# A change to a kernel

A Trainium2 kernel in raw Bass. Each change is traced through the code before it is run; then its result is given, and at the end why.

## The inputs

From the reference program:

~~~python
kernel_name = 'mk_lm_tower_d1_tok_ids256_r4_63e016'
~~~

The reference program's inputs, by name, type and shape:

~~~text
x: int32 [8, 512]
L0_tok_E0: float32 [25000, 75]
L0_tok_E1: float32 [25000, 75]
L0_tok_W0: float32 [75, 64]
L0_tok_b0: float32 [64]
L0_tok_W1: float32 [75, 64]
L0_tok_b1: float32 [64]
L0_tok_Wa: float32 [64, 1]
L0_tok_ba: float32 [1]
L0_attn_Q: float32 [8, 32, 64]
L0_attn_K: float32 [8, 32, 64]
L0_attn_VO: float32 [8, 64, 64]
L0_ffn_W1: float32 [64, 256]
L0_ffn_b1: float32 [256]
L0_ffn_Wg: float32 [256, 8]
L0_ffn_bg: float32 [8]
L0_ffn_Wd: float32 [8, 256, 64]
L0_ffn_bd: float32 [8, 64]
~~~

## The kernel

This version passes the check below.

~~~python
from contextlib import ExitStack
import numpy as np
import concourse.bass as bass
from concourse import mybir
FP32 = mybir.dt.float32
FP32R = mybir.dt.float32r
INT32 = mybir.dt.int32
ALU = mybir.AluOpType
ACT = mybir.ActivationFunctionType
AX = mybir.AxisListType
B, T, C = 8, 512, 64
VOCAB, EMB = 25000, 75
H, R = 8, 32
HID, NE = 256, 8
P = 128
J = T // P
HG = P // R
G = H // HG
M = HID // P
NT = H * J
GT = HG * J
LEAD = NT - 8
S_BANKS, ST_BANKS, P_BUFS = 3, 2, 4
EPS = 1e-5
EXP_LN = "natural_log_exp_and_others"
SHARED = [("ctx_t", -1), ("q1", 1), ("k1", 1), ("x2_t", -1), ("hid0", -1), ("hid1", -1), ("row1", 0), ("gate", -1),
          ("y0", -1), ("y1", -1), ("y2", -1), ("y3", -1), ("v1a", 1), ("v1b", 1),
          ("e0_t", 2), ("e1_t", 2), ("proj", 2), ("proj_t", 2), ("row0", 1), ("x_t", 2),
          ("q0", 2), ("k0", 2), ("v0a", 2), ("v0b", 2)]
POS = {name: n for n, (name, _) in enumerate(SHARED)}
LINKS = {"alpha": 9, "ln1": 7, "ln2": 7, "h1": 1, "row": 4, "gate": 7}
def real(b):
    return not isinstance(b, int) or 0 <= b < B
def at_least(eng, sem, value):
    if not isinstance(value, int) or value > 0:
        eng.wait_ge(sem, value)
def lm_tower(nc, tokens, emb, W0, b0, W1, b1, Wa, ba, QT, KT, VOT, fW1, fb1, Wg, bg, WdT, bd, out):
    ctx = ExitStack()
    with ctx:
        def sb(name, shape, dt=FP32):
            return ctx.enter_context(nc.sbuf_tensor(name, shape, dt))
        def pb(name):
            return ctx.enter_context(nc.psum_tensor(name, [P, 512], FP32))
        def sem(name):
            return ctx.enter_context(nc.semaphore(name))
        ident = sb("ident", [P, P])
        emb_w = sb("emb_w", [EMB, 2, C])
        emb_b = sb("emb_b", [P, 1])
        wa = sb("wa", [P, C])
        ba_s = sb("ba_s", [P, 1])
        w_raw = sb("w_raw", [P, 256 + 256 + 512 + 256])
        w_hi = sb("w_hi", [P, 1280], FP32R)
        w_lo = sb("w_lo", [P, 1280], FP32R)
        QO, KO, VO_, FO = 0, 256, 512, 1024
        fb1_s = sb("fb1_s", [P, M])
        wg = sb("wg", [P, M, NE])
        bg_s = sb("bg_s", [P, NE])
        wd = sb("wd", [P, M, NE * C])
        bd_s = sb("bd_s", [P, NE * C])
        rank = sb("rank", [P, NE])
        half = sb("half", [P, J])
        idx = sb("idx", [P, J], INT32)
        rows = sb("rows", [P, J, 2 * EMB])
        rows_t = sb("rows_t", [EMB, 2, T])
        proj = sb("proj", [P, T])
        lw = sb("lw", [P, J * 2, C])
        logit = sb("logit", [P, J, 2])
        lmax = sb("lmax", [P, J])
        alpha = sb("alpha", [P, J, 2])
        lsum = sb("lsum", [P, J])
        h_now = sb("h_now", [P, J, C])
        h_all = sb("h_all", [P, B, J * C])
        mean = [sb(f"mean{n}", [P, J]) for n in range(2)]
        cent = [sb(f"cent{n}", [P, J, C]) for n in range(2)]
        sq = [sb(f"sq{n}", [P, J, C]) for n in range(2)]
        var = [sb(f"var{n}", [P, J]) for n in range(2)]
        rstd = [sb(f"rstd{n}", [P, J]) for n in range(2)]
        xs = [sb(f"xs{n}", [P, J, 2 * C], FP32R) for n in range(2)]
        xt = [sb(f"xt{n}", [P, T], FP32R) for n in range(2)]
        raw_q = [sb(f"raw_q{g}", [P, 2, T], FP32R) for g in range(G)]
        raw_k = [sb(f"raw_k{g}", [P, 2, T], FP32R) for g in range(G)]
        raw_v = [sb(f"raw_v{g}", [P, J, HG * C]) for g in range(G)]
        full_q = sb("full_q", [P, T])
        qst = sb("qst", [3 * R + 2, H, T], FP32R)
        kst = sb("kst", [3 * R + 2, H, T], FP32R)
        val = sb("val", [P, H, J, C])
        neg_max = sb("neg_max", [P, NT])
        den = sb("den", [P, NT])
        ln_den = sb("ln_den", [P, NT])
        shift = sb("shift", [P, J, HG])
        shift_s = sb("shift_s", [P, J, 2, HG], FP32R)
        shift_t = sb("shift_t", [2 * HG, T], FP32R)
        prob = sb("prob", [P, P_BUFS, T])
        ctx_s = sb("ctx_s", [P, T])
        h1 = sb("h1", [P, J, C])
        hid = sb("hid", [P, M, T])
        gl = sb("gl", [P, J, NE])
        gmax = sb("gmax", [P, J])
        gd = sb("gd", [P, J, NE])
        ge = sb("ge", [P, J, NE])
        gsum = sb("gsum", [P, J])
        gp = sb("gp", [P, J])
        geq = sb("geq", [P, J, NE])
        gtop = sb("gtop", [P, J])
        coef = sb("coef", [P, J, NE])
        yb = sb("yb", [P, 2, NE, C])
        yc = sb("yc", [P, NE, C])
        res = sb("res", [P, J, C])
        s_ps = [pb(f"s_ps{n}") for n in range(S_BANKS)]
        st_ps = [pb(f"st_ps{n}") for n in range(ST_BANKS)]
        ctx_ps = pb("ctx_ps")
        sh_ps = [pb(f"sh_ps{n}") for n in range(2)]
        def bank(name):
            return sh_ps[POS[name] % 2]
        w_loaded, w_split, const_ready = sem("w_loaded"), sem("w_split"), sem("const_ready")
        idx_loaded, rows_loaded, rows_free = sem("idx_loaded"), sem("rows_loaded"), sem("rows_free")
        filled = {name: sem(f"filled_{name}") for name, _ in SHARED}
        emptied = {name: sem(f"emptied_{name}") for name, _ in SHARED}
        alpha_in, alpha_exp = sem("alpha_in"), sem("alpha_exp")
        var_ready = [sem(f"var_ready{n}") for n in range(2)]
        rstd_ready = [sem(f"rstd_ready{n}") for n in range(2)]
        xs_ready = [sem(f"xs_ready{n}") for n in range(2)]
        stacked = [sem(f"stacked{h}") for h in range(H)]
        v_stored = [sem(f"v_stored{h}") for h in range(H)]
        s_done, max_done, s_exp = sem("s_done"), sem("max_done"), sem("s_exp")
        ln_done, shift_ready = sem("ln_done"), sem("shift_ready")
        shift_stored = [sem(f"shift_stored{g}") for g in range(G)]
        st_done, p_done, pv_done = sem("st_done"), sem("p_done"), sem("pv_done")
        ctx_read = sem("ctx_read")
        gate_in, gate_exp, coef_ready = sem("gate_in"), sem("gate_exp"), sem("coef_ready")
        y_used, res_ready, out_stored = sem("y_used"), sem("res_ready"), sem("out_stored")
        pool_step = sem("pool_step")
        pool_turn, sync_turn = sem("pool_turn"), sem("sync_turn")
        link_sem = {name: sem(f"link_{name}") for name in LINKS}
        STACK = 6 * 16
        block = ctx.enter_context(nc.Block())
        def s_tile(i, t):
            return (i, t + LEAD) if t < NT - LEAD else (i + 1, t + LEAD - NT)
        def lagged(i, t):
            return s_tile(i, t - 1) if t else (i, LEAD - 1)
        def wait_sync(sp, sema, value):
            at_least(sp, sema, value)
            if not isinstance(value, int):
                sp.sem_inc(sync_turn, 1)
        def load_idx(sp, b):
            wait_sync(sp, rows_loaded, 16 * J * b)
            sp.dma_start(idx[:, :], tokens[b, :].rearrange("(p j) -> p j", j=J)).then_inc(idx_loaded, 16)
        def stack_head(sp, b, h):
            g, r = h // HG, (h % HG) * R
            wait_sync(sp, emptied[f"q{g}"], b + 1)
            wait_sync(sp, emptied[f"k{g}"], b + 1)
            wait_sync(sp, st_done, NT * (b - 1) + J * (h + 1))
            for dst, src, parts in ((qst, raw_q, (0, 1, 0)), (kst, raw_k, (0, 0, 1))):
                for slot, part in enumerate(parts):
                    sp.dma_start(dst[slot * R:(slot + 1) * R, h, :].bitcast(FP32), src[g][r:r + R, part, :].bitcast(FP32)).then_inc(stacked[h], 16)
        def store_shift(sp, b, g):
            wait_sync(sp, emptied[f"row{g}"], b + 1)
            for part in range(2):
                sp.dma_start(qst[3 * R + part:3 * R + part + 1, g * HG:(g + 1) * HG, :].bitcast(FP32),
                             shift_t[part * HG:(part + 1) * HG, :].bitcast(FP32)).then_inc(shift_stored[g], 16)
        def store_out(sp, b):
            wait_sync(sp, res_ready, J * (b + 1))
            sp.dma_start(out[b, :, :].rearrange("(p j) c -> p (j c)", j=J), res[:, :, :].rearrange("p j c -> p (j c)")).then_inc(out_stored, 16)
        def sync_body(sp, i):
            for t in range(NT):
                if t % J == J - 1 and real(i + 1):
                    stack_head(sp, i + 1, t // J)
                if t == 12 and real(i):
                    store_shift(sp, i, 1)
                if t == 0 and real(i + 2):
                    load_idx(sp, i + 2)
                if t == 21 and real(i - 1):
                    store_out(sp, i - 1)
                if t == 28 and real(i + 1):
                    store_shift(sp, i + 1, 0)
        @block.sync
        def _(sp):
            sp.sem_inc(out_stored, 16)
            for half_ in range(2):
                p = slice(half_ * C, (half_ + 1) * C)
                for off, src in ((QO, QT), (KO, KT), (VO_, VOT), (FO, fW1)):
                    sp.dma_start(w_raw[p, off:off + src.shape[1]], src).then_inc(w_loaded, 16)
            sp.dma_start(emb_w[:, 0, :], W0).then_inc(w_loaded, 16)
            sp.dma_start(emb_w[:, 1, :], W1).then_inc(w_loaded, 16)
            sp.dma_start(emb_b[0:C, :], b0).then_inc(w_loaded, 16)
            sp.dma_start(emb_b[C:P, :], b1).then_inc(w_loaded, 16)
            sp.dma_start(wa[:, :], Wa.to_broadcast([P, C])).then_inc(w_loaded, 16)
            sp.dma_start(ba_s[:, :], ba.to_broadcast([P, 1])).then_inc(w_loaded, 16)
            sp.dma_start(fb1_s[:, :], fb1).then_inc(w_loaded, 16)
            sp.dma_start(wg[:, :, :], Wg.rearrange("(m p) e -> p m e", p=P)).then_inc(w_loaded, 16)
            sp.dma_start(bg_s[:, :], bg.to_broadcast([P, NE])).then_inc(w_loaded, 16)
            sp.dma_start(wd[:, :, :], WdT.rearrange("(m p) f -> p m f", p=P)).then_inc(w_loaded, 16)
            sp.dma_start(bd_s[:, :], bd.to_broadcast([P, NE * C])).then_inc(w_loaded, 16)
            for i in (-2, -1, 0):
                sync_body(sp, i)
            with sp.Fori(1, B - 2) as i:
                sync_body(sp, i)
            for i in (B - 2, B - 1, B):
                sync_body(sp, i)
            sp.wait_ge(out_stored, 16 * (B + 1))
        W_ALL = 16 * (8 + 11)
        def gather(pool, b):
            at_least(pool, idx_loaded, 16 * (b + 1))
            at_least(pool, filled["e1_t"], b)
            pool.sem_inc(pool_turn, 1)
            for j in range(J):
                nc.gpsimd.indirect_dma_start(out=rows[:, j, :], out_offset=None, in_=emb,
                                             in_offset=bass.IndirectOffsetOnAxis(ap=idx[:, j:j + 1], axis=0)
                                             ).then_inc(rows_loaded, 16)
        def inverse_std(pool, b, n):
            at_least(pool, var_ready[n], b + 1)
            nc.gpsimd.tensor_tensor(rstd[n][:, :], var[n][:, :], half[:, :], ALU.pow).then_inc(rstd_ready[n], 1)
        def mix(pool, b, j):
            at_least(pool, emptied[f"y{j}"], b + 1)
            at_least(pool, coef_ready, b + 1)
            k = 4 * (J * b + j)
            if j:
                at_least(pool, res_ready, J * b + j)
            nc.gpsimd.tensor_tensor(yc[:, :, :], yb[:, j % 2, :, :], coef[:, j, :].unsqueeze(2).to_broadcast([P, NE, C]),
                                    ALU.mult).then_inc(pool_step, 1)
            pool.wait_ge(pool_step, k + 1)
            nc.gpsimd.tensor_tensor(yc[:, 0:4, :], yc[:, 0:4, :], yc[:, 4:8, :], ALU.add).then_inc(pool_step, 1)
            pool.wait_ge(pool_step, k + 2)
            nc.gpsimd.tensor_tensor(yc[:, 0:2, :], yc[:, 0:2, :], yc[:, 2:4, :], ALU.add).then_inc(pool_step, 1)
            pool.wait_ge(pool_step, k + 3)
            nc.gpsimd.tensor_tensor(yc[:, 0, :], yc[:, 0, :], yc[:, 1, :], ALU.add).then_inc(pool_step, 1)
            pool.wait_ge(pool_step, k + 4)
            nc.gpsimd.tensor_tensor(res[:, j, :], yc[:, 0, :], h1[:, j, :], ALU.add).then_inc(res_ready, 1)
        def store_v(pool, b, h):
            g = h // HG
            at_least(pool, emptied[f"v{g}a"], b + 1)
            at_least(pool, emptied[f"v{g}b"], b + 1)
            at_least(pool, pv_done, NT // 2 * (b - 1) + J // 2 * (h + 1))
            pool.sem_inc(pool_turn, 1)
            c0 = (h % HG) * C
            nc.gpsimd.tensor_copy(val[:, h, :, :], raw_v[g][:, :, c0:c0 + C]).then_inc(v_stored[h], 1)
        def pool_body(pool, i):
            for t in range(NT):
                if t == 0 and real(i + 2):
                    gather(pool, i + 2)
                if t == 2 and real(i):
                    store_v(pool, i, H - 1)
                if t == 4 and real(i - 1):
                    inverse_std(pool, i - 1, 1)
                if t % J == 2 and t >= 6 and real(i + 1):
                    store_v(pool, i + 1, t // J - 1)
                if 13 <= t < 13 + J and real(i - 1):
                    mix(pool, i - 1, t - 13)
                if t == 24 and real(i + 2):
                    inverse_std(pool, i + 2, 0)
        @block.gpsimd
        def _(pool):
            nc.gpsimd.memset(ident[:, :], 0.0).then_inc(const_ready, 1)
            pool.wait_ge(const_ready, 1)
            nc.gpsimd.affine_select(out=ident[:, :], in_=ident[:, :], compare_op=ALU.not_equal, fill=1.0, base=0,
                                    pattern=[[-1, P]], channel_multiplier=1).then_inc(const_ready, 1)
            nc.gpsimd.iota(rank[:, :], pattern=[[-1, NE]], base=NE, channel_multiplier=0,
                           allow_small_or_imprecise_dtypes=True).then_inc(const_ready, 1)
            nc.gpsimd.memset(half[:, :], -0.5).then_inc(const_ready, 1)
            pool.wait_ge(const_ready, 4)
            nc.gpsimd.memset(kst[3 * R:3 * R + 2, :, :].bitcast(FP32), 1.0).then_inc(const_ready, 1)
            pool.wait_ge(const_ready, 5)
            for i in (-2, -1, 0):
                pool_body(pool, i)
            with pool.Fori(1, B - 2) as i:
                pool_body(pool, i)
            for i in (B - 2, B - 1, B):
                pool_body(pool, i)
        def exp_scores(act, b, n):
            at_least(act, max_done, NT * b + n + 1)
            ps = s_ps[n % S_BANKS]
            nc.scalar.activation(ps[:, :], ps[:, :], ACT.Exp, bias=neg_max[:, n:n + 1], scale=-1.0,
                                 accum_out=den[:, n:n + 1]).then_inc(s_exp, 1)
        def exp_probs(act, b, n):
            at_least(act, st_done, NT * b + n + 1)
            at_least(act, pv_done, NT // 2 * b + n // 2 - 1)
            nc.scalar.activation(prob[:, n % P_BUFS, :], st_ps[n % ST_BANKS][:, :], ACT.Exp, scale=-1.0).then_inc(p_done, 1)
        def log_sum(act, b, g):
            at_least(act, s_exp, NT * b + GT * (g + 1))
            nc.scalar.activation(ln_den[:, GT * g:GT * (g + 1)], den[:, GT * g:GT * (g + 1)], ACT.Ln).then_inc(ln_done, 1)
        def alpha_weights(act, b):
            at_least(act, alpha_in, b + 1)
            nc.scalar.activation(alpha[:, :, :], logit[:, :, :], ACT.Exp).then_inc(alpha_exp, 1)
        def gate_weights(act, b):
            at_least(act, gate_in, b + 1)
            nc.scalar.activation(ge[:, :, :], gd[:, :, :], ACT.Exp).then_inc(gate_exp, 1)
        def gelu(act, b, m):
            at_least(act, filled[f"hid{m}"], b + 1)
            nc.scalar.activation(hid[:, m, :], bank(f"hid{m}")[:, :], ACT.Gelu, bias=fb1_s[:, m:m + 1]).then_inc(emptied[f"hid{m}"], 1)
        def act_body(act, i):
            for t in range(NT):
                b, n = lagged(i, t)
                if real(b):
                    exp_scores(act, b, n)
                if real(i):
                    exp_probs(act, i, t)
                if t == 9 and real(i):
                    log_sum(act, i, 1)
                if t == 10 and real(i - 1):
                    for m in range(M):
                        gelu(act, i - 1, m)
                    act.preload_act_table_set(EXP_LN)
                if t == 13 and real(i - 1):
                    gate_weights(act, i - 1)
                if t == 24 and real(i + 2):
                    alpha_weights(act, i + 2)
                if t == 25 and real(i + 1):
                    log_sum(act, i + 1, 0)
        @block.scalar
        def _(act):
            act.preload_act_table_set(EXP_LN)
            act.wait_ge(w_loaded, W_ALL)
            for i in (-2, -1, 0):
                act_body(act, i)
            with act.Fori(1, B - 2) as i:
                act_body(act, i)
            for i in (B - 2, B - 1, B):
                act_body(act, i)
        def links(dve, name, b):
            count = [0]
            def link(ins):
                count[0] += 1
                ins.then_inc(link_sem[name], 1)
                dve.wait_ge(link_sem[name], LINKS[name] * b + count[0])
                assert count[0] <= LINKS[name]
            return link
        V = nc.vector
        def wide(small, n):
            return small.unsqueeze(2).to_broadcast([P, J, n])
        def row_max(dve, b, n):
            at_least(dve, s_done, NT * b + n + 1)
            V.tensor_reduce(neg_max[:, n:n + 1], s_ps[n % S_BANKS][:, :], AX.X, ALU.min).then_inc(max_done, 1)
        def rows_out(dve, b):
            for n in range(2):
                at_least(dve, filled[f"e{n}_t"], b + 1)
                V.tensor_copy(rows_t[:, n, :], bank(f"e{n}_t")[0:EMB, :]).then_inc(emptied[f"e{n}_t"], 1)
        def proj_out(dve, b):
            at_least(dve, filled["proj"], b + 1)
            V.tensor_scalar(proj[:, :], bank("proj")[:, :], emb_b[:, 0:1], None, ALU.add).then_inc(emptied["proj"], 1)
        def mix_embeddings(dve, b):
            link = links(dve, "alpha", b)
            at_least(dve, filled["proj_t"], b + 1)
            ps = bank("proj_t")[:, :].rearrange("p (k c) -> p k c", c=C)
            lflat = logit[:, :, :].rearrange("p j n -> p (j n)")
            link(V.tensor_tensor(lw[:, :, :], ps, wa[:, :].unsqueeze(1).to_broadcast([P, 2 * J, C]), ALU.mult))
            link(V.tensor_reduce(lflat, lw[:, :, :], AX.X, ALU.add))
            link(V.tensor_scalar(lflat, lflat, ba_s[:, 0:1], None, ALU.add))
            link(V.tensor_reduce(lmax[:, :], logit[:, :, :], AX.X, ALU.max))
            V.tensor_tensor(logit[:, :, :], logit[:, :, :], wide(lmax[:, :], 2), ALU.subtract).then_inc(alpha_in, 1)
            at_least(dve, alpha_exp, b + 1)
            link(V.tensor_reduce(lsum[:, :], alpha[:, :, :], AX.X, ALU.add))
            link(V.reciprocal(lsum[:, :], lsum[:, :]))
            link(V.tensor_tensor(alpha[:, :, :], alpha[:, :, :], wide(lsum[:, :], 2), ALU.mult))
            aflat = alpha[:, :, :].rearrange("p j n -> p (j n)").unsqueeze(2).to_broadcast([P, 2 * J, C])
            V.tensor_tensor(lw[:, :, :], ps, aflat, ALU.mult).then_inc(emptied["proj_t"], 1)
            at_least(dve, emptied["proj_t"], b + 1)
            w4 = lw[:, :, :].rearrange("p (j n) c -> p j n c", n=2)
            h_b = h_all[:, b, :].rearrange("p (j c) -> p j c", c=C)
            link(V.tensor_tensor(h_b, w4[:, :, 0, :], w4[:, :, 1, :], ALU.add))
            link(V.tensor_tensor(h_now[:, :, :], w4[:, :, 0, :], w4[:, :, 1, :], ALU.add))
            layer_norm(dve, b, 0, h_now[:, :, :])
        def layer_norm(dve, b, n, x):
            link = links(dve, f"ln{n + 1}", b)
            link(V.tensor_reduce(mean[n][:, :], x, AX.X, ALU.add))
            link(V.tensor_scalar(mean[n][:, :], mean[n][:, :], 1.0 / C, None, ALU.mult))
            link(V.tensor_tensor(cent[n][:, :, :], x, wide(mean[n][:, :], C), ALU.subtract))
            link(V.tensor_tensor(sq[n][:, :, :], cent[n][:, :, :], cent[n][:, :, :], ALU.mult))
            link(V.tensor_reduce(var[n][:, :], sq[n][:, :, :], AX.X, ALU.add))
            V.tensor_scalar(var[n][:, :], var[n][:, :], 1.0 / C, EPS, ALU.mult, ALU.add).then_inc(var_ready[n], 1)
            at_least(dve, rstd_ready[n], b + 1)
            link(V.tensor_tensor(sq[n][:, :, :], cent[n][:, :, :], wide(rstd[n][:, :], C), ALU.mult))
            link(V.tensor_copy(xs[n][:, :, 0:C], sq[n][:, :, :]))
            V.tensor_tensor(xs[n][:, :, C:2 * C], sq[n][:, :, :], xs[n][:, :, 0:C].bitcast(FP32), ALU.subtract).then_inc(xs_ready[n], 1)
        def x_out(dve, b, n):
            name = ("x_t", "x2_t")[n]
            at_least(dve, filled[name], b + 1)
            V.tensor_copy(xt[n][:, :], bank(name)[:, :]).then_inc(emptied[name], 1)
        def split_qk(dve, b, g, which):
            name = f"{which}{g}"
            raw, scale = (raw_q, -1.0 / C ** 0.5) if which == "q" else (raw_k, 1.0)
            at_least(dve, filled[name], b + 1)
            if which == "q":
                for h in range(g * HG, (g + 1) * HG):
                    at_least(dve, stacked[h], STACK * b)
            ps = bank(name)[:, :]
            V.tensor_scalar(raw[g][:, 0, :], ps, scale, None, ALU.mult).then_inc(emptied[name + "_hi"], 1)
            dve.wait_ge(emptied[name + "_hi"], b + 1)
            V.scalar_tensor_tensor(raw[g][:, 1, :], ps, scale, raw[g][:, 0, :].bitcast(FP32), ALU.mult, ALU.subtract).then_inc(emptied[name], 1)
        for which in "qk":
            for g in range(G):
                emptied[f"{which}{g}_hi"] = sem(f"high_{which}{g}")
        def v_out(dve, b, g, part):
            name = f"v{g}" + "ab"[part]
            at_least(dve, filled[name], b + 1)
            if part == 0:
                for h in range(g * HG, (g + 1) * HG):
                    at_least(dve, v_stored[h], b)
            V.tensor_copy(raw_v[g][:, 2 * part:2 * part + 2, :].rearrange("p j c -> p (j c)"), bank(name)[:, :]).then_inc(emptied[name], 1)
        def shift_parts(dve, b, g):
            at_least(dve, ln_done, G * b + g + 1)
            cols = slice(GT * g, GT * (g + 1))
            ld = ln_den[:, cols].rearrange("p (h j) -> p j h", j=J)
            nm = neg_max[:, cols].rearrange("p (h j) -> p j h", j=J)
            V.tensor_tensor(shift[:, :, :], ld, nm, ALU.subtract).then_inc(link_sem["row"], 1)
            dve.wait_ge(link_sem["row"], 4 * b + 2 * g + 1)
            V.tensor_copy(shift_s[:, :, 0, :], shift[:, :, :]).then_inc(link_sem["row"], 1)
            dve.wait_ge(link_sem["row"], 4 * b + 2 * g + 2)
            V.tensor_tensor(shift_s[:, :, 1, :], shift[:, :, :], shift_s[:, :, 0, :].bitcast(FP32), ALU.subtract).then_inc(shift_ready, 1)
        def shift_out(dve, b, g):
            at_least(dve, filled[f"row{g}"], b + 1)
            if g == 0:
                at_least(dve, shift_stored[1], 32 * b)
            else:
                at_least(dve, shift_stored[0], 32 * (b + 1))
            V.tensor_copy(shift_t[:, :], bank(f"row{g}")[0:2 * HG, :]).then_inc(emptied[f"row{g}"], 1)
        def ctx_out(dve, b):
            at_least(dve, pv_done, NT // 2 * (b + 1))
            V.tensor_copy(ctx_s[:, :], ctx_ps[:, :]).then_inc(ctx_read, 1)
        def add_attention(dve, b):
            link = links(dve, "h1", b)
            at_least(dve, filled["ctx_t"], b + 1)
            ps = bank("ctx_t")[:, :].rearrange("p (j c) -> p j c", j=J)
            h_b = h_all[:, b, :].rearrange("p (j c) -> p j c", c=C)
            dve.wait_ge(out_stored, 16 * (b + 1))
            link(V.tensor_tensor(h1[:, :, :], ps[:, :, 0:C], h_b, ALU.add))
            V.tensor_tensor(h1[:, :, :], ps[:, :, C:2 * C], h1[:, :, :], ALU.add).then_inc(emptied["ctx_t"], 1)
            at_least(dve, emptied["ctx_t"], b + 1)
            layer_norm(dve, b, 1, h1[:, :, :])
        def route(dve, b):
            link = links(dve, "gate", b)
            at_least(dve, filled["gate"], b + 1)
            ps = bank("gate")[:, 0:J * NE].rearrange("p (j e) -> p j e", e=NE)
            V.tensor_tensor(gl[:, :, :], ps, bg_s[:, :].unsqueeze(1).to_broadcast([P, J, NE]), ALU.add).then_inc(emptied["gate"], 1)
            at_least(dve, emptied["gate"], b + 1)
            link(V.tensor_reduce(gmax[:, :], gl[:, :, :], AX.X, ALU.max))
            V.tensor_tensor(gd[:, :, :], gl[:, :, :], wide(gmax[:, :], NE), ALU.subtract).then_inc(gate_in, 1)
            at_least(dve, gate_in, b + 1)
            link(V.tensor_scalar(geq[:, :, :], gd[:, :, :], 0.0, None, ALU.is_ge))
            link(V.tensor_tensor(geq[:, :, :], geq[:, :, :], rank[:, :].unsqueeze(1).to_broadcast([P, J, NE]), ALU.mult))
            link(V.tensor_reduce(gtop[:, :], geq[:, :, :], AX.X, ALU.max))
            link(V.tensor_tensor(geq[:, :, :], geq[:, :, :], wide(gtop[:, :], NE), ALU.is_equal))
            at_least(dve, gate_exp, b + 1)
            link(V.tensor_reduce(gsum[:, :], ge[:, :, :], AX.X, ALU.add))
            link(V.reciprocal(gp[:, :], gsum[:, :]))
            V.tensor_tensor(coef[:, :, :], geq[:, :, :], wide(gp[:, :], NE), ALU.mult).then_inc(coef_ready, 1)
        def y_out(dve, b, j):
            at_least(dve, filled[f"y{j}"], b + 1)
            if j >= 2:
                at_least(dve, res_ready, J * b + j - 1)
            V.tensor_tensor(yb[:, j % 2, :, :].rearrange("p e c -> p (e c)"), bank(f"y{j}")[:, :], bd_s[:, :], ALU.add).then_inc(emptied[f"y{j}"], 1)
        def vector_body(dve, i):
            for t in range(NT):
                b, n = s_tile(i, t)
                if real(b):
                    row_max(dve, b, n)
                if real(i - 1):
                    if t == 1:
                        ctx_out(dve, i - 1)
                    if t == 4:
                        add_attention(dve, i - 1)
                    if t == 8:
                        x_out(dve, i - 1, 1)
                    if t == 12:
                        route(dve, i - 1)
                    if 13 <= t < 13 + J:
                        y_out(dve, i - 1, t - 13)
                if real(i):
                    if t == 10:
                        shift_parts(dve, i, 1)
                    if t == 11:
                        shift_out(dve, i, 1)
                if real(i + 1):
                    if t == 6:
                        split_qk(dve, i + 1, 1, "q")
                    if t == 7:
                        split_qk(dve, i + 1, 1, "k")
                    if t in (17, 18):
                        v_out(dve, i + 1, 1, t - 17)
                    if t == 26:
                        shift_parts(dve, i + 1, 0)
                    if t == 27:
                        shift_out(dve, i + 1, 0)
                if real(i + 2):
                    if t == 20:
                        rows_out(dve, i + 2)
                    if t == 22:
                        proj_out(dve, i + 2)
                    if t == 24:
                        mix_embeddings(dve, i + 2)
                    if t == 28:
                        x_out(dve, i + 2, 0)
                    if t == 29:
                        split_qk(dve, i + 2, 0, "q")
                    if t == 30:
                        split_qk(dve, i + 2, 0, "k")
                    if t == 31:
                        v_out(dve, i + 2, 0, 0)
                        v_out(dve, i + 2, 0, 1)
        @block.vector
        def _(dve):
            dve.wait_ge(w_loaded, W_ALL)
            V.tensor_copy(w_hi[:, :], w_raw[:, :]).then_inc(w_split, 1)
            dve.wait_ge(w_split, 1)
            V.tensor_tensor(w_lo[:, :], w_raw[:, :], w_hi[:, :].bitcast(FP32), ALU.subtract).then_inc(w_split, 1)
            dve.wait_ge(const_ready, 5)
            for i in (-2, -1, 0):
                vector_body(dve, i)
            with dve.Fori(1, B - 2) as i:
                vector_body(dve, i)
            for i in (B - 2, B - 1, B):
                vector_body(dve, i)
        PE = nc.tensor
        def claim(pe, i, name):
            at = POS[name] - 2
            body = i
            for _ in range(3 * len(SHARED)):
                if at < 0:
                    at += len(SHARED)
                    body = body - 1
                prev, rel = SHARED[at]
                if isinstance(body + rel, int) and body + rel < 0 and body < -3:
                    return
                if real(body + rel):
                    at_least(pe, emptied[prev], body + rel + 1)
                    return
                at -= 2
        def scores(pe, b, n):
            h, c = divmod(n, J)
            if c == 0:
                pe.wait_ge(stacked[h], STACK * (b + 1))
            if n < S_BANKS:
                last = max(m for m in range(NT) if m % S_BANKS == n)
                at_least(pe, s_exp, NT * (b - 1) + last + 1)
            else:
                at_least(pe, s_exp, NT * b + n - S_BANKS + 1)
            PE.matmul(s_ps[n % S_BANKS][:, :], qst[0:3 * R, h, c * P:(c + 1) * P], kst[0:3 * R, h, :],
                      start=True, stop=True).then_inc(s_done, 1)
        def scores_t(pe, b, n):
            h, c = divmod(n, J)
            if n % GT == 0:
                pe.wait_ge(shift_stored[n // GT], 32 * (b + 1))
            at_least(pe, p_done, NT * b + n - ST_BANKS + 1)
            PE.matmul(st_ps[n % ST_BANKS][:, :], kst[:, h, c * P:(c + 1) * P], qst[:, h, :],
                      start=True, stop=True).then_inc(st_done, 1)
        def context(pe, b, pair):
            h, c = divmod(2 * pair, J)
            if c == 0:
                pe.wait_ge(v_stored[h], b + 1)
            if pair == 0:
                at_least(pe, ctx_read, b)
            pe.wait_ge(p_done, NT * b + 2 * pair + 2)
            for d in range(2):
                last = PE.matmul(ctx_ps[d * C:(d + 1) * C, :], val[:, h, c + d, :], prob[:, (2 * pair + d) % P_BUFS, :],
                                 start=(pair == 0), stop=(pair == NT // 2 - 1))
            last.then_inc(pv_done, 1)
        def transposes(pe, i, name, pieces, rows_):
            claim(pe, i, name)
            for j, piece in enumerate(pieces):
                last = PE.transpose(bank(name)[0:rows_, j * P:(j + 1) * P], piece, ident[:, :])
            last.then_inc(filled[name], 1)
        def embed_t(pe, i, b):
            at_least(pe, rows_loaded, 16 * J * (b + 1))
            for n in range(2):
                transposes(pe, i, f"e{n}_t", [rows[:, j, n * EMB:(n + 1) * EMB] for j in range(J)], EMB)
        def embed_proj(pe, i, b):
            claim(pe, i, "proj")
            for n in range(2):
                at_least(pe, emptied[f"e{n}_t"], b + 1)
                last = PE.matmul(bank("proj")[n * C:(n + 1) * C, :], emb_w[:, n, :], rows_t[:, n, :], start=True, stop=True)
            last.then_inc(filled["proj"], 1)
        def two_pass(out_ap, parts, moving, off=None):
            PE.matmul(out_ap, parts[0], moving, start=True, stop=False)
            return PE.matmul(out_ap, parts[1], moving, start=False, stop=True)
        def project_qk(pe, i, b, g, which):
            name = f"{which}{g}"
            claim(pe, i, name)
            at_least(pe, emptied["x_t"], b + 1)
            o = (QO if which == "q" else KO) + g * P
            two_pass(bank(name)[:, :], (w_hi[:, o:o + P], w_lo[:, o:o + P]), xt[0][:, :]).then_inc(filled[name], 1)
        def project_v(pe, i, b, g, part):
            name = f"v{g}" + "ab"[part]
            claim(pe, i, name)
            at_least(pe, emptied["x_t"], b + 1)
            o = VO_ + g * HG * C
            for d in range(2):
                tok = slice((2 * part + d) * P, (2 * part + d + 1) * P)
                dst = bank(name)[:, d * HG * C:(d + 1) * HG * C]
                PE.matmul(dst, xt[0][:, tok], w_hi[:, o:o + HG * C], start=True, stop=False)
                last = PE.matmul(dst, xt[0][:, tok], w_lo[:, o:o + HG * C], start=False, stop=True)
            last.then_inc(filled[name], 1)
        def shift_row(pe, i, b, g):
            at_least(pe, shift_ready, G * b + g + 1)
            transposes(pe, i, f"row{g}", [shift_s[:, j, :, :].bitcast(FP32).rearrange("p a h -> p (a h)") for j in range(J)], 2 * HG)
        def hidden(pe, i, b, m):
            name = f"hid{m}"
            claim(pe, i, name)
            at_least(pe, emptied["x2_t"], b + 1)
            o = FO + m * P
            two_pass(bank(name)[:, :], (w_hi[:, o:o + P], w_lo[:, o:o + P]), xt[1][:, :]).then_inc(filled[name], 1)
        def gate(pe, i, b):
            claim(pe, i, "gate")
            for m in range(M):
                at_least(pe, emptied[f"hid{m}"], b + 1)
            for j in range(J):
                for m in range(M):
                    last = PE.matmul(bank("gate")[:, j * NE:(j + 1) * NE], hid[:, m, j * P:(j + 1) * P], wg[:, m, :],
                                     start=(m == 0), stop=(m == M - 1))
            last.then_inc(filled["gate"], 1)
        def experts(pe, i, b, j):
            name = f"y{j}"
            claim(pe, i, name)
            for m in range(M):
                last = PE.matmul(bank(name)[:, :], hid[:, m, j * P:(j + 1) * P], wd[:, m, :], start=(m == 0), stop=(m == M - 1))
            last.then_inc(filled[name], 1)
        def tensor_body(pe, i):
            for t in range(NT):
                b, n = s_tile(i, t)
                if real(b):
                    scores(pe, b, n)
                if real(i):
                    scores_t(pe, i, t)
                if t == 0 and real(i - 1):
                    context(pe, i - 1, NT // 2 - 1)
                if t % 2 == 0 and t >= 2 and real(i):
                    context(pe, i, t // 2 - 1)
                if real(i - 1):
                    if t == 3:
                        at_least(pe, ctx_read, i)
                        transposes(pe, i, "ctx_t", [ctx_s[:, j * P:(j + 1) * P] for j in range(J)], P)
                    if t == 7:
                        at_least(pe, xs_ready[1], i)
                        transposes(pe, i, "x2_t", [xs[1][:, j, :].bitcast(FP32) for j in range(J)], P)
                    if t in (8, 9):
                        hidden(pe, i, i - 1, t - 8)
                    if t == 11:
                        gate(pe, i, i - 1)
                    if 12 <= t < 12 + J:
                        experts(pe, i, i - 1, t - 12)
                if real(i) and t == 10:
                    shift_row(pe, i, i, 1)
                if real(i + 1):
                    if t == 5:
                        project_qk(pe, i, i + 1, 1, "q")
                    if t == 6:
                        project_qk(pe, i, i + 1, 1, "k")
                    if t in (16, 17):
                        project_v(pe, i, i + 1, 1, t - 16)
                    if t == 26:
                        shift_row(pe, i, i + 1, 0)
                if real(i + 2):
                    if t == 19:
                        embed_t(pe, i, i + 2)
                    if t == 21:
                        embed_proj(pe, i, i + 2)
                    if t == 23:
                        at_least(pe, emptied["proj"], i + 3)
                        transposes(pe, i, "proj_t", [proj[:, j * P:(j + 1) * P] for j in range(J)], P)
                    if t == 27:
                        at_least(pe, xs_ready[0], i + 3)
                        transposes(pe, i, "x_t", [xs[0][:, j, :].bitcast(FP32) for j in range(J)], P)
                    if t == 28:
                        project_qk(pe, i, i + 2, 0, "q")
                    if t == 29:
                        project_qk(pe, i, i + 2, 0, "k")
                    if t in (30, 31):
                        project_v(pe, i, i + 2, 0, t - 30)
        @block.tensor
        def _(pe):
            pe.wait_ge(const_ready, 5)
            pe.wait_ge(w_split, 2)
            for i in (-2, -1, 0):
                tensor_body(pe, i)
            with pe.Fori(1, B - 2) as i:
                tensor_body(pe, i)
            for i in (B - 2, B - 1, B):
                tensor_body(pe, i)
def kernel(x, L0_tok_E0, L0_tok_E1, L0_tok_W0, L0_tok_b0, L0_tok_W1, L0_tok_b1, L0_tok_Wa, L0_tok_ba,
           L0_attn_Q, L0_attn_K, L0_attn_VO, L0_ffn_W1, L0_ffn_b1, L0_ffn_Wg, L0_ffn_bg, L0_ffn_Wd, L0_ffn_bd):
    import concourse.bacc as bacc
    from concourse.bass_utils import run_bass_kernel_spmd
    a = np.ascontiguousarray
    arrays = {
        "tokens": a(x),
        "emb": a(np.concatenate([np.asarray(L0_tok_E0), np.asarray(L0_tok_E1)], axis=1)),
        "W0": a(L0_tok_W0), "b0": a(np.asarray(L0_tok_b0).reshape(C, 1)),
        "W1": a(L0_tok_W1), "b1": a(np.asarray(L0_tok_b1).reshape(C, 1)),
        "Wa": a(np.asarray(L0_tok_Wa).reshape(1, C)), "ba": a(np.asarray(L0_tok_ba).reshape(1, 1)),
        "QT": a(np.asarray(L0_attn_Q).reshape(H * R, C).T), "KT": a(np.asarray(L0_attn_K).reshape(H * R, C).T),
        "VOT": a(np.asarray(L0_attn_VO).transpose(1, 0, 2).reshape(C, H * C)),
        "fW1": a(L0_ffn_W1), "fb1": a(np.asarray(L0_ffn_b1).reshape(M, P).T),
        "Wg": a(L0_ffn_Wg), "bg": a(np.asarray(L0_ffn_bg).reshape(1, NE)),
        "WdT": a(np.asarray(L0_ffn_Wd).transpose(1, 0, 2).reshape(HID, NE * C)),
        "bd": a(np.asarray(L0_ffn_bd).reshape(1, NE * C)),
    }
    nc = bacc.Bacc("TRN2", target_bir_lowering=False, num_devices=1)
    aps = {n: nc.dram_tensor(n, v.shape, mybir.dt.from_np(v.dtype), kind="ExternalInput").ap() for n, v in arrays.items()}
    out = nc.dram_tensor("out", (B, T, C), FP32, kind="ExternalOutput").ap()
    lm_tower(nc, out=out, **aps)
    r = run_bass_kernel_spmd(nc, [arrays], core_ids=[0])
    return r.results[0]["out"]
~~~

## The check

Each version is built for the chip and then run in the instruction-level simulator with its race detector on. The run must end, and the outputs must be finite and agree with the reference within bounds. A version can fail by a data race, a semaphore race, a deadlock, NaN or inf, wrong values, a read of memory that it has not written, or a refusal by the build. The simulator fills memory that was never written with NaN and refuses most reads of bytes that still belong to an earlier tile.

## Change 1, to the kernel above

~~~diff
--- before.py
+++ after.py
@@ -20,13 +20,13 @@
 NT = H * J
 GT = HG * J
 LEAD = NT - 8
+Y_SLOTS = [17, 19, 23, 24]
 S_BANKS, ST_BANKS, P_BUFS = 3, 2, 4
 EPS = 1e-5
 EXP_LN = "natural_log_exp_and_others"
-SHARED = [("ctx_t", -1), ("q1", 1), ("k1", 1), ("x2_t", -1), ("hid0", -1), ("hid1", -1), ("row1", 0), ("gate", -1),
-          ("y0", -1), ("y1", -1), ("y2", -1), ("y3", -1), ("v1a", 1), ("v1b", 1),
-          ("e0_t", 2), ("e1_t", 2), ("proj", 2), ("proj_t", 2), ("row0", 1), ("x_t", 2),
-          ("q0", 2), ("k0", 2), ("v0a", 2), ("v0b", 2)]
+SHARED = [("ctx_t", -1), ("q1", 1), ("k1", 1), ("x2_t", -1), ("hid0", -1), ("hid1", -1), ("row1", 0),
+          ("v1a", 1), ("v1b", 1), ("e0_t", 2), ("e1_t", 2), ("gate", -1), ("proj", 2), ("y0", -1), ("proj_t", 2), ("y1", -1),
+          ("y2", -1), ("y3", -1), ("x_t", 2), ("row0", 1), ("q0", 2), ("k0", 2), ("v0a", 2), ("v0b", 2)]
 POS = {name: n for n, (name, _) in enumerate(SHARED)}
 LINKS = {"alpha": 9, "ln1": 7, "ln2": 7, "h1": 1, "row": 4, "gate": 7}
 def real(b):
@@ -169,9 +169,9 @@
                     store_shift(sp, i, 1)
                 if t == 0 and real(i + 2):
                     load_idx(sp, i + 2)
-                if t == 21 and real(i - 1):
+                if t == 26 and real(i - 1):
                     store_out(sp, i - 1)
-                if t == 28 and real(i + 1):
+                if t == 27 and real(i + 1):
                     store_shift(sp, i + 1, 0)
         @block.sync
         def _(sp):
@@ -236,18 +236,18 @@
             nc.gpsimd.tensor_copy(val[:, h, :, :], raw_v[g][:, :, c0:c0 + C]).then_inc(v_stored[h], 1)
         def pool_body(pool, i):
             for t in range(NT):
-                if t == 0 and real(i + 2):
-                    gather(pool, i + 2)
                 if t == 2 and real(i):
                     store_v(pool, i, H - 1)
-                if t == 4 and real(i - 1):
+                if t == 5 and real(i - 1):
                     inverse_std(pool, i - 1, 1)
+                if t == 6 and real(i + 2):
+                    gather(pool, i + 2)
                 if t % J == 2 and t >= 6 and real(i + 1):
                     store_v(pool, i + 1, t // J - 1)
-                if 13 <= t < 13 + J and real(i - 1):
-                    mix(pool, i - 1, t - 13)
-                if t == 24 and real(i + 2):
+                if t == 22 and real(i + 2):
                     inverse_std(pool, i + 2, 0)
+                if t in Y_SLOTS and real(i - 1):
+                    mix(pool, i - 1, Y_SLOTS.index(t))
         @block.gpsimd
         def _(pool):
             nc.gpsimd.memset(ident[:, :], 0.0).then_inc(const_ready, 1)
@@ -296,15 +296,15 @@
                     exp_probs(act, i, t)
                 if t == 9 and real(i):
                     log_sum(act, i, 1)
-                if t == 10 and real(i - 1):
+                if t == 12 and real(i - 1):
                     for m in range(M):
                         gelu(act, i - 1, m)
                     act.preload_act_table_set(EXP_LN)
-                if t == 13 and real(i - 1):
+                if t == 16 and real(i - 1):
                     gate_weights(act, i - 1)
-                if t == 24 and real(i + 2):
+                if t == 19 and real(i + 2):
                     alpha_weights(act, i + 2)
-                if t == 25 and real(i + 1):
+                if t == 24 and real(i + 1):
                     log_sum(act, i + 1, 0)
         @block.scalar
         def _(act):
@@ -316,8 +316,8 @@
                 act_body(act, i)
             for i in (B - 2, B - 1, B):
                 act_body(act, i)
-        def links(dve, name, b):
-            count = [0]
+        def links(dve, name, b, before=0):
+            count = [before]
             def link(ins):
                 count[0] += 1
                 ins.then_inc(link_sem[name], 1)
@@ -337,7 +337,7 @@
         def proj_out(dve, b):
             at_least(dve, filled["proj"], b + 1)
             V.tensor_scalar(proj[:, :], bank("proj")[:, :], emb_b[:, 0:1], None, ALU.add).then_inc(emptied["proj"], 1)
-        def mix_embeddings(dve, b):
+        def embedding_logits(dve, b):
             link = links(dve, "alpha", b)
             at_least(dve, filled["proj_t"], b + 1)
             ps = bank("proj_t")[:, :].rearrange("p (k c) -> p k c", c=C)
@@ -347,6 +347,9 @@
             link(V.tensor_scalar(lflat, lflat, ba_s[:, 0:1], None, ALU.add))
             link(V.tensor_reduce(lmax[:, :], logit[:, :, :], AX.X, ALU.max))
             V.tensor_tensor(logit[:, :, :], logit[:, :, :], wide(lmax[:, :], 2), ALU.subtract).then_inc(alpha_in, 1)
+        def mix_embeddings(dve, b):
+            link = links(dve, "alpha", b, 4)
+            ps = bank("proj_t")[:, :].rearrange("p (k c) -> p k c", c=C)
             at_least(dve, alpha_exp, b + 1)
             link(V.tensor_reduce(lsum[:, :], alpha[:, :, :], AX.X, ALU.add))
             link(V.reciprocal(lsum[:, :], lsum[:, :]))
@@ -358,8 +361,8 @@
             h_b = h_all[:, b, :].rearrange("p (j c) -> p j c", c=C)
             link(V.tensor_tensor(h_b, w4[:, :, 0, :], w4[:, :, 1, :], ALU.add))
             link(V.tensor_tensor(h_now[:, :, :], w4[:, :, 0, :], w4[:, :, 1, :], ALU.add))
-            layer_norm(dve, b, 0, h_now[:, :, :])
-        def layer_norm(dve, b, n, x):
+        def centre(dve, b, n):
+            x = (h_now, h1)[n][:, :, :]
             link = links(dve, f"ln{n + 1}", b)
             link(V.tensor_reduce(mean[n][:, :], x, AX.X, ALU.add))
             link(V.tensor_scalar(mean[n][:, :], mean[n][:, :], 1.0 / C, None, ALU.mult))
@@ -367,6 +370,8 @@
             link(V.tensor_tensor(sq[n][:, :, :], cent[n][:, :, :], cent[n][:, :, :], ALU.mult))
             link(V.tensor_reduce(var[n][:, :], sq[n][:, :, :], AX.X, ALU.add))
             V.tensor_scalar(var[n][:, :], var[n][:, :], 1.0 / C, EPS, ALU.mult, ALU.add).then_inc(var_ready[n], 1)
+        def normalise(dve, b, n):
+            link = links(dve, f"ln{n + 1}", b, 5)
             at_least(dve, rstd_ready[n], b + 1)
             link(V.tensor_tensor(sq[n][:, :, :], cent[n][:, :, :], wide(rstd[n][:, :], C), ALU.mult))
             link(V.tensor_copy(xs[n][:, :, 0:C], sq[n][:, :, :]))
@@ -425,8 +430,7 @@
             link(V.tensor_tensor(h1[:, :, :], ps[:, :, 0:C], h_b, ALU.add))
             V.tensor_tensor(h1[:, :, :], ps[:, :, C:2 * C], h1[:, :, :], ALU.add).then_inc(emptied["ctx_t"], 1)
             at_least(dve, emptied["ctx_t"], b + 1)
-            layer_norm(dve, b, 1, h1[:, :, :])
-        def route(dve, b):
+        def gate_logits(dve, b):
             link = links(dve, "gate", b)
             at_least(dve, filled["gate"], b + 1)
             ps = bank("gate")[:, 0:J * NE].rearrange("p (j e) -> p j e", e=NE)
@@ -434,6 +438,8 @@
             at_least(dve, emptied["gate"], b + 1)
             link(V.tensor_reduce(gmax[:, :], gl[:, :, :], AX.X, ALU.max))
             V.tensor_tensor(gd[:, :, :], gl[:, :, :], wide(gmax[:, :], NE), ALU.subtract).then_inc(gate_in, 1)
+        def route(dve, b):
+            link = links(dve, "gate", b, 1)
             at_least(dve, gate_in, b + 1)
             link(V.tensor_scalar(geq[:, :, :], gd[:, :, :], 0.0, None, ALU.is_ge))
             link(V.tensor_tensor(geq[:, :, :], geq[:, :, :], rank[:, :].unsqueeze(1).to_broadcast([P, J, NE]), ALU.mult))
@@ -458,44 +464,54 @@
                         ctx_out(dve, i - 1)
                     if t == 4:
                         add_attention(dve, i - 1)
-                    if t == 8:
+                        centre(dve, i - 1, 1)
+                    if t == 7:
+                        normalise(dve, i - 1, 1)
+                    if t == 9:
                         x_out(dve, i - 1, 1)
-                    if t == 12:
+                    if t == 15:
+                        gate_logits(dve, i - 1)
+                    if t == 17:
                         route(dve, i - 1)
-                    if 13 <= t < 13 + J:
-                        y_out(dve, i - 1, t - 13)
+                    if t in Y_SLOTS:
+                        y_out(dve, i - 1, Y_SLOTS.index(t))
                 if real(i):
                     if t == 10:
                         shift_parts(dve, i, 1)
-                    if t == 11:
+                    if t == 12:
                         shift_out(dve, i, 1)
                 if real(i + 1):
+                    if t == 5:
+                        split_qk(dve, i + 1, 1, "q")
                     if t == 6:
-                        split_qk(dve, i + 1, 1, "q")
-                    if t == 7:
                         split_qk(dve, i + 1, 1, "k")
-                    if t in (17, 18):
-                        v_out(dve, i + 1, 1, t - 17)
-                    if t == 26:
+                    if t in (13, 14):
+                        v_out(dve, i + 1, 1, t - 13)
+                    if t == 25:
                         shift_parts(dve, i + 1, 0)
                     if t == 27:
                         shift_out(dve, i + 1, 0)
                 if real(i + 2):
+                    if t == 14:
+                        rows_out(dve, i + 2)
+                    if t == 16:
+                        proj_out(dve, i + 2)
+                    if t == 18:
+                        embedding_logits(dve, i + 2)
                     if t == 20:
-                        rows_out(dve, i + 2)
-                    if t == 22:
-                        proj_out(dve, i + 2)
-                    if t == 24:
                         mix_embeddings(dve, i + 2)
+                    if t == 21:
+                        centre(dve, i + 2, 0)
+                    if t == 23:
+                        normalise(dve, i + 2, 0)
+                    if t == 26:
+                        x_out(dve, i + 2, 0)
                     if t == 28:
-                        x_out(dve, i + 2, 0)
+                        split_qk(dve, i + 2, 0, "q")
                     if t == 29:
-                        split_qk(dve, i + 2, 0, "q")
-                    if t == 30:
                         split_qk(dve, i + 2, 0, "k")
-                    if t == 31:
-                        v_out(dve, i + 2, 0, 0)
-                        v_out(dve, i + 2, 0, 1)
+                    if t in (30, 31):
+                        v_out(dve, i + 2, 0, t - 30)
         @block.vector
         def _(dve):
             dve.wait_ge(w_loaded, W_ALL)
@@ -627,43 +643,43 @@
                     if t == 3:
                         at_least(pe, ctx_read, i)
                         transposes(pe, i, "ctx_t", [ctx_s[:, j * P:(j + 1) * P] for j in range(J)], P)
-                    if t == 7:
+                    if t == 8:
                         at_least(pe, xs_ready[1], i)
                         transposes(pe, i, "x2_t", [xs[1][:, j, :].bitcast(FP32) for j in range(J)], P)
-                    if t in (8, 9):
-                        hidden(pe, i, i - 1, t - 8)
-                    if t == 11:
-                        gate(pe, i, i - 1)
-                    if 12 <= t < 12 + J:
-                        experts(pe, i, i - 1, t - 12)
-                if real(i) and t == 10:
+                    if t in (10, 11):
+                        hidden(pe, i, i - 1, t - 10)
+                if real(i) and t == 11:
                     shift_row(pe, i, i, 1)
                 if real(i + 1):
+                    if t == 4:
+                        project_qk(pe, i, i + 1, 1, "q")
                     if t == 5:
-                        project_qk(pe, i, i + 1, 1, "q")
-                    if t == 6:
                         project_qk(pe, i, i + 1, 1, "k")
-                    if t in (16, 17):
-                        project_v(pe, i, i + 1, 1, t - 16)
-                    if t == 26:
-                        shift_row(pe, i, i + 1, 0)
+                    if t in (12, 13):
+                        project_v(pe, i, i + 1, 1, t - 12)
+                if t == 13 and real(i + 2):
+                    embed_t(pe, i, i + 2)
+                if t == 14 and real(i - 1):
+                    gate(pe, i, i - 1)
+                if t == 15 and real(i + 2):
+                    embed_proj(pe, i, i + 2)
+                if t == 17 and real(i + 2):
+                    at_least(pe, emptied["proj"], i + 3)
+                    transposes(pe, i, "proj_t", [proj[:, j * P:(j + 1) * P] for j in range(J)], P)
+                if t + 1 in Y_SLOTS and real(i - 1):
+                    experts(pe, i, i - 1, Y_SLOTS.index(t + 1))
+                if t == 25 and real(i + 2):
+                    at_least(pe, xs_ready[0], i + 3)
+                    transposes(pe, i, "x_t", [xs[0][:, j, :].bitcast(FP32) for j in range(J)], P)
+                if t == 26 and real(i + 1):
+                    shift_row(pe, i, i + 1, 0)
                 if real(i + 2):
-                    if t == 19:
-                        embed_t(pe, i, i + 2)
-                    if t == 21:
-                        embed_proj(pe, i, i + 2)
-                    if t == 23:
-                        at_least(pe, emptied["proj"], i + 3)
-                        transposes(pe, i, "proj_t", [proj[:, j * P:(j + 1) * P] for j in range(J)], P)
                     if t == 27:
-                        at_least(pe, xs_ready[0], i + 3)
-                        transposes(pe, i, "x_t", [xs[0][:, j, :].bitcast(FP32) for j in range(J)], P)
+                        project_qk(pe, i, i + 2, 0, "q")
                     if t == 28:
-                        project_qk(pe, i, i + 2, 0, "q")
-                    if t == 29:
                         project_qk(pe, i, i + 2, 0, "k")
-                    if t in (30, 31):
-                        project_v(pe, i, i + 2, 0, t - 30)
+                    if t in (29, 30):
+                        project_v(pe, i, i + 2, 0, t - 29)
         @block.tensor
         def _(pe):
             pe.wait_ge(const_ready, 5)
~~~

### Trace

1. Hunks in order.
- `Y_SLOTS` is new. `SHARED` is reordered, which for some names changes `POS`, the bank parity and the `claim` predecessor.
- Sync: `store_out` moves 21→26 and `store_shift(i + 1, 0)` moves 28→27.
- Pool: `gather` moves 0→6, `inverse_std` 4→5 and 24→22, and `mix` goes to 17, 19, 23, 24.
- ACT: `gelu` moves 10→12, `gate_weights` 13→16, `alpha_weights` 24→19, `log_sum` 25→24.
- `links` gains `before`. `mix_embeddings`, `layer_norm` and `route` are each split in two, touching `link_sem`, `lw`, `logit`, `cent`, `sq`, `var`, `gl` and `gd`.
- The vector and tensor slots are rescheduled for most shared names.

2. Does `SHARED` match the PE issue order? New positions: ctx_t 0, q1 1, k1 2, x2_t 3, hid0 4, hid1 5, row1 6, v1a 7, v1b 8, e0_t 9, e1_t 10, gate 11, proj 12, y0 13, proj_t 14, y1 15, y2 16, y3 17, x_t 18, row0 19, q0 20, k0 21, v0a 22, v0b 23. PE slots: ctx_t 3, q1 4, k1 5, x2_t 8, hid0 10, hid1 11, row1 11, v1a 12, v1b 13, e0/e1 13, gate 14, proj 15, y0 16, proj_t 17, y1 18, y2 22, y3 23, x_t 25, row0 26, q0 27, k0 28, v0 29 and 30. At t=11, `hidden` stands before `shift_row` in the text; at t=13, `project_v` stands before `embed_t`. The orders agree, so each claim names the last user of its bank.

3. Do the split link counters still add up? `embedding_logits` makes 4 links, and `mix_embeddings` starts at 4 and makes 3 + 2, reaching 9 = `LINKS["alpha"]`. `centre` makes 5; `normalise` starts at 5 and makes 2, reaching 7. `gate_logits` makes 1; `route` starts at 1 and makes 6, reaching 7. The vector engine makes these increments in its own order, each followed by its own wait, so the values are met exactly.

4. Does splitting open a read of a half-finished buffer? `mix_embeddings` rewrites `lw` only after `alpha_exp`, and the earlier `lw` reader was linked. `normalise` rewrites `sq` after the linked reduce into `var`, and waits `rstd_ready`. `route` waits `gate_in`. `centre` on `h1` follows `at_least(dve, emptied["ctx_t"], b + 1)`; on `h_now` it follows a linked write. All are ordered.

5. Claims in the first half of a middle body, i = 1.
- k1 at PE t=5 waits for `emptied["ctx_t"]`, from vector t=4. Vector t=4 needs `s_done` from PE t=4, already issued.
- x2_t at PE t=8 needs q1 (vector 5) and `xs_ready[1]` (vector 7). The latter needs Pool t=5, which needs `var_ready` from vector t=4. Pool ahead of it has only `store_v(i, 7)` at t=2, needing `pv_done` from PE t=0.
- hid0 at PE t=10 needs k1 (vector 6) and x2_t (vector 9); vector 9 needs PE scores at t=9. All of these can proceed.
- hid1 at PE t=11 needs x2_t, already emptied.

6. Now row1 at PE t=11, i = 1. `shift_row` waits `shift_ready` from vector t=10, which needs `log_sum` at ACT t=9; that is fine. Then `transposes` calls `claim(pe, i, "row1")`: `at = 6 - 2 = 4`, which is `("hid0", -1)`. In the `Fori`, i is symbolic, so `real(body + rel)` is true and PE waits `emptied["hid0"] >= i - 1 + 1 = 1`.

Who raises it? Only `gelu`, by `.then_inc(emptied[f"hid{m}"], 1)`, now at `if t == 12 and real(i - 1)`. In bodies -2, -1 and 0, `real(i - 1)` is false, so the semaphore is still 0 on entry to i = 1, and the wait needs `gelu(0, 0)` of this body.

7. Can ACT reach `gelu` at t=12 while PE stands in t=11? In `act_body` at t=12 the order is `exp_scores`, then `exp_probs(act, i, 12)`, then `gelu`. `exp_scores` there takes `lagged(i, 12)`, that is `s_tile(i, 11)`, whose scores PE issued at the start of t=11; it passes. `exp_probs(i, 12)` waits `st_done >= NT*b + 13`. The increments of `st_done` come from `scores_t(pe, i, t)`, one per t, and n = 12 is issued at PE t=12. PE is at t=11 behind the claim, having issued n = 0..11, so `st_done` stops at 32 + 12 = 44 against 45.

PE waits for ACT's `gelu`; ACT, ahead of that `gelu`, waits for a PE matmul that stands after the claim. The cycle has no other producer on either semaphore. The Trainium skill's architecture page says each engine runs its own instruction stream and they meet only through semaphores, and its PSUM page says that ACT's queue is strict FIFO, so `gelu` cannot overtake `exp_probs`.

8. Is the cycle really new? With the earlier slots row1 was at PE t=10 and `gelu` at ACT t=10; `exp_probs(i, 10)` needed `scores_t(i, 10)`, which PE issues at the top of t=10, ahead of `shift_row`. The claim was met. The change puts `gelu` two slots later and row1 one slot later, which turns the order round.

9. Does body 0 get through? There row1's claim finds `real(-1)` false for hid0 and falls to `("k1", 1)` at index 2, so it waits for `emptied["k1"]` from vector t=6. That passes. So the stop comes at i = 1.

10. Remaining places that might fault before i = 1. `gather` at Pool t=6 waits `idx_loaded` and `filled["e1_t"] >= b`, so `rows` is free; `embed_t` waits the full `16 * J * (b + 1)`. Sync t=27 runs `stack_head` for h = 6, needing `st_done` through PE t=27, then `store_shift` on `row0`, emptied at vector t=27; neither depends on a later item. `shift_out(i + 1, 0)` at vector t=27 follows PE row0 at t=26, whose claim falls back to e0_t at 9, emptied at vector t=14. x_t at PE 25 claims proj_t, emptied at vector 20. No unordered access appears in these, and no shape or operand is altered.

11. Weighing: the cycle between PE's row1 claim and ACT's `exp_probs(1, 12)` is certain on every schedule, since both sides are in-order streams with fixed wait values. Nothing found in bodies -2 to 0 is met earlier. The forecast is a run that stops in body 1, with PE waiting for `emptied["hid0"]` and ACT for `st_done`.

Verdict before the run: it deadlocks (chance of passing: 3 in 100).

### Result

The version deadlocked.

~~~text
DeadlockException: Deadlock detected!
simulate(): machine quiescent with 41 timeline(s) still parked — deadlock:
  core 0 I-132: parked on SemWait { wait: SyncWait { sync_type: semaphore, id: 149, ant_name: Some("emptied_row0"), wait_mode: sem_ge_imm, wait_value: Some(1), wait_reg: None }, receive_overhead_ns: 0 }
  core 0 I-1914: parked on SemWait { wait: SyncWait { sync_type: semaphore, id: 178, ant_name: Some("s_done"), wait_mode: sem_ge_imm, wait_value: Some(7), wait_reg: None }, receive_overhead_ns: 7 }
[cut]
~~~

## Trying a fix

The vector engine is parked on `s_done` >= 7: `row_max` of batch 0, tile 6, which `s_tile` puts in body -1 at t=14. Sync is parked on `emptied_row0` >= 1, its t=27 `store_shift`. The rest is cut. In body -1 PE reaches `embed_t` at t=13; `e1_t` is at 10 in `SHARED`, so `claim` waits for `v1b`, emptied at vector t=14 behind that `row_max`. The seventh `scores` stands at PE t=14, behind the claim. `embed_t` at 13, with `v1b` emptied at 14, closes this cycle. A repair can let PE issue the t=14 scores before the `e1_t` claim; slot 14 keeps the order before `gate`. Steps 6 and 7 found the same slip in body 1: `row1` needs `hid0`. Moving `gelu` to t=11 puts it behind `exp_probs(i, 11)` only, and keeps row1's slot.

~~~diff
--- before.py
+++ after.py
@@ -297,5 +297,5 @@
                 if t == 9 and real(i):
                     log_sum(act, i, 1)
-                if t == 12 and real(i - 1):
+                if t == 11 and real(i - 1):
                     for m in range(M):
                         gelu(act, i - 1, m)
@@ -658,5 +658,5 @@
                     if t in (12, 13):
                         project_v(pe, i, i + 1, 1, t - 12)
-                if t == 13 and real(i + 2):
+                if t == 14 and real(i + 2):
                     embed_t(pe, i, i + 2)
                 if t == 14 and real(i - 1):
~~~

At t=14 the vector engine empties `v1b` before `rows_out`, whose banks PE fills before the `gate` claim on `e0_t`. At t=11 PE has issued `scores_t` and `hidden` for both halves before row1's claim, so `gelu` can run. Each of the 24 claims now names a buffer emptied no later than its own slot. The moved reads of `rows` and of the `hid0` and `hid1` banks keep their waits. A missed hazard elsewhere in the large reschedule is the remaining risk. Chance of passing: 88 in 100.

The patched version passed the check.

The run confirms that the patched version builds, ends and agrees with the reference; it was not run on a chip. Both edits cure by order. PE's own wait is among the cut lines; that PE stands at the `e1_t` claim is read from the code and from `s_done` stopping short of 7. No run tested the `gelu` hunk alone, so the need for it rests on the code. "behind `exp_probs(i, 11)` only" is false: `exp_scores` of slot 11 and the waits on `filled` of hid0 and hid1 also stand before it. Given up is a slot of lead: `rows_out` and `gelu` now wait on PE work of their own slot.

## Why change 1 failed

The rule comes from the code: an item that PE waits for in slot t must not stand on the vector engine behind `row_max` of slot t + 1, since PE issues that slot's `scores` only after the wait. The first kernel kept to it: `embed_t` stood at t=19 and v1b was emptied at t=18.

On ACT the same rule holds for `exp_probs`: a `gelu` that PE waits for in slot t must not stand behind `exp_probs` of slot t + 1. This second cycle follows from the code; no run showed it alone.

The Trainium skill's PSUM page states that VectorE's queue is strict FIFO and that matmuls complete in program order, so a chip would hang too (not run).

The trace in hindsight. The forecast of a deadlock was right, but the run met another cycle first: steps 6 and 7 describe row1's claim of hid0 in body 1, which the run never reaches.

Step 9, "So the stop comes at i = 1", is false: it is i = -1. Step 11, "Nothing found in bodies -2 to 0 is met earlier", records the omission: `e1_t`'s claim of v1b was never tried. Its forecast of a stop in body 1 is false with it, and so is its claim that the row1 cycle is certain on every schedule.

The row1 cycle recounts correctly (44 against 45) and would have been a second deadlock. The patched version lacks it: `gelu` stands at ACT t=11, where its `exp_probs` needs only what PE issued ahead of row1's claim.

To carry over. When slots in a software-pipelined schedule are moved, compare every bank claim's slot with the slot that empties its predecessor, from the first prologue body on: an emptying that stands behind a wait on a matmul which PE issues only after the claim deadlocks.
